# A change to a kernel

A Trainium2 kernel in raw Bass. Each change is traced through the code before it is run; then its result is given, and at the end why.

## The inputs

From the reference program:

~~~python
kernel_name = 'mk_decoder_preln_d1_seqx_r8_2e1750'
~~~

The reference program's inputs, by name, type and shape:

~~~text
x: float32 [16, 128, 256]
ctx_512: float32 [16, 128, 64]
L0_attn_Wq: float32 [256, 256]
L0_attn_Wk: float32 [256, 64]
L0_attn_Wv: float32 [256, 64]
L0_attn_Wo: float32 [256, 256]
L0_attn_bo: float32 [256]
L0_xattn_q_norm_w: float32 [256]
L0_xattn_k_norm_w: float32 [64]
L0_xattn_w_out: float32 [256, 256]
L0_ffn_router_w: float32 [256, 8]
L0_ffn_w1: float32 [8, 256, 1024]
L0_ffn_w2: float32 [8, 512, 256]
L0_ffn_w_gate: float32 [256, 1024]
L0_ffn_w_up: float32 [256, 1024]
L0_ffn_w_down: float32 [1024, 256]
~~~

## The kernel

This version passes the check below. Parts that the changes do not touch are left out, as marked.

~~~python
from contextlib import ExitStack
import numpy as np
import concourse.bass as bass
from concourse import mybir
ALU = mybir.AluOpType
ACT = mybir.ActivationFunctionType
AX = mybir.AxisListType
F32 = mybir.dt.float32
F32R = mybir.dt.float32r
BF16 = mybir.dt.bfloat16
F16 = mybir.dt.float16
I32 = mybir.dt.int32
P = 128
D = 256
HEADS, GROUPS, HD = 16, 4, 16
KVD = GROUPS * HD
QKV = D + 2 * KVD
EPS = 1e-5
SCALE = 1.0 / HD ** 0.5
MASKED = -1e30
EXPERTS, INTER, TOPK = 8, 512, 2
SHARED = 2 * INTER
KT = D // P
# ... lines 24 to 29 left out
KV = 2 * GROUPS
HALF = HEADS // 2
# ... lines 32 to 34 left out
def constants(B, TILES):
# ... lines 36 to 40 left out
    squares = np.stack([ident, causal, earlier, first], 1).astype(np.float32)
# ... lines 42 to 44 left out
    rope = np.stack([cos, sin], 1).astype(np.float32)
# ... lines 46 to 48 left out
    lanes = np.broadcast_to(row, (P, row.size)).copy()
    token = P * np.arange(B)[None, :] + t[:, None]
    row_ids = (TOPK * token[:, None, :] + np.arange(TOPK)[None, :, None]).astype(np.int32)
    return squares, rope, lanes, row_ids
def decoder_layer(nc, a, out):
    x, ctx_512 = a["x"], a["ctx_512"]
    B = x.shape[0]
# ... lines 56 to 64 left out
    L_ONES = L_CARRY + EXPERTS * B
# ... lines 66 to 71 left out
    tokens = sb("tokens", [P, B, D], F32)
# ... lines 73 to 77 left out
    rt_hi = sb("rt_hi", [P, KT, D], F32R)
    rt_lo = sb("rt_lo", [P, KT, D], F32R)
    squares = sb("squares", [P, 4, P], F32)
    identity, earlier_fp = squares[:, 0], squares[:, 2]
    lane = sb("lane", [P, L_ONES + EXPERTS], F32)
# ... lines 83 to 86 left out
    minus_half = sb("minus_half", [P, B], F32)
# ... lines 88 to 94 left out
    wproj_hi = sb("wproj_hi", [P, 2, KT, D], F32R)
    wproj_lo = sb("wproj_lo", [P, 2, KT, D], F32R)
    bias_hi = sb("bias_hi", [P, D], F32R)
    bias_lo = sb("bias_lo", [P, D], F32R)
    first_row = sb("first_row", [P, P], F32R)
    raw = sb("raw", [P, KT * 2 * SHARED + FT * 2 * D], F32)
    raw_qkv = sb("raw_qkv", [P, KT, QKV], F32)
    raw_proj = sb("raw_proj", [P, 2, KT, D], F32)
    raw_bias = sb("raw_bias", [P, D], F32)
    raw_router = sb("raw_router", [P, KT, EXPERTS], F32)
    mask_bf = sb("mask_bf", [P, 4, P], BF16)
    ident_bf = sb("ident_bf", [P, P], BF16)
    rope = sb("rope", [P, 2, HD], F32)
    norm_w = sb("norm_w", [P, D + KVD], F32)
    cos_w = sb("cos_w", [P, D + KVD], F32)
    sin_w = sb("sin_w", [P, D + KVD], F32)
    cross_kv = sb("cross_kv", [P, B, KV, BLOCK], BF16)
    stack = [sb(f"stack{s}", [P, HEADS + KV, BLOCK], BF16) for s in range(2)]
    remainder = [sb(f"remainder{a}", [P, QKV], F32) for a in range(2)]
    cross_stack = sb("cross_stack", [P, HEADS, BLOCK], BF16)
    q_fp = sb("q_fp", [P, D], F32)
    q_sin = sb("q_sin", [P, D], F32)
    qT = [sb(f"qT{a}", [P, HEADS, P], BF16) for a in range(2)]
    kT = [sb(f"kT{a}", [P, GROUPS, P], BF16) for a in range(2)]
# ... lines 119 to 122 left out
    heads = [sb(f"heads{a}", [P, HEADS, HD], F32) for a in range(2)]
    denom = [sb(f"denom{a}", [P, HEADS], F32) for a in range(2)]
    mixed = [sb(f"mixed{a}", [P, HEADS, HD], F32) for a in range(2)]
    ctx_sb = sb("ctx_sb", [P, B, KVD], F32)
    k_rstd = sb("k_rstd", [P, B], F32)
    empty_rows = sb("empty_rows", [P, ROW], F32)
    phase_a.close()
    kv_fp = raw[:, 0:B * 2 * KVD].rearrange("p (b n) -> p b n", b=B)
    kv_a = raw[:, B * 2 * KVD:2 * B * 2 * KVD].rearrange("p (b n) -> p b n", b=B)
    kv_b = raw[:, 2 * B * 2 * KVD:3 * B * 2 * KVD].rearrange("p (b n) -> p b n", b=B)
# ... lines 133 to 178 left out
    psum_a = ExitStack()
    ps_scores = psum_a.enter_context(nc.psum_tensor("ps_scores", [P, HALF, P], F32))
    ps_probs = psum_a.enter_context(nc.psum_tensor("ps_probs", [P, HALF, P], F32))
    ps_stack = psum_a.enter_context(nc.psum_tensor("ps_stack", [P, HALF, P], BF16))
    ps_heads = psum_a.enter_context(nc.psum_tensor("ps_heads", [P, 512], F32))
    ps_proj = psum_a.enter_context(nc.psum_tensor("ps_proj", [P, 512], F32))
    ps_actT = psum_a.enter_context(nc.psum_tensor("ps_actT", [P, 4, P], F32))
    psum_a.close()
    psum_c = ExitStack()
    ps_gu = [psum_c.enter_context(nc.psum_tensor(f"ps_gu{u}", [P, 2, INTER], F32)) for u in range(2)]
    ps_hT = psum_c.enter_context(nc.psum_tensor("ps_hT", [P, FT, P], F32))
    ps_y = psum_c.enter_context(nc.psum_tensor("ps_y", [P, 512], F32))
    ps_router = psum_c.enter_context(nc.psum_tensor("ps_router", [P, 512], F32))
    ps_xT = psum_c.enter_context(nc.psum_tensor("ps_xT", [P, 4, P], F32))
    psum_c.close()
# ... lines 194 to 201 stand in the diff
        "filled", "hi_made", "lo_made", "kv_step", "kv_var", "kv_pow", "kv_src", "kv_h", "kv_r", "kv_m", "kv_l"])
    shared_hi, shared_lo, a_ends, b_ends = map(sem, ["shared_hi", "shared_lo", "a_ends", "b_ends"])
    def each(names, n):
        return [[sem(f"{name}{i}") for i in range(n)] for name in names]
    stats_done, moments_done, var_eps, rstd_done, xn_done = each(
        ["stats_done", "moments_done", "var_eps", "rstd_done", "xn_done"], 2)
    act_turned, act_hi_done, act_lo_done, projected, proj_read = each([
        "act_turned", "act_hi_done", "act_lo_done", "projected", "proj_read"], 3)
    parts_h, parts_m, parts_l, stack_turned, stack_kept = each([
        "parts_h", "parts_m", "parts_l", "stack_turned", "stack_kept"], 2)
    q_rest, rope_step, q_done = map(sem, ["q_rest", "rope_step", "q_done"])
    scored, max_done, shifted, exp_done, probs_turned, prob_hi_done, prob_lo_done = each([
        "scored", "max_done", "shifted", "exp_done", "probs_turned", "prob_hi_done", "prob_lo_done"], 2)
    heads_done, heads_summed, heads_read, mixed_done = each([
        "heads_done", "heads_summed", "heads_read", "mixed_done"], 2)
    b_stats, b_moments, b_var, b_rstd, b_xn, b_kept = map(sem, ["b_stats", "b_moments", "b_var", "b_rstd", "b_xn", "b_kept"])
    b_turned, b_hi, b_lo, b_routed, b_logits = map(sem, ["b_turned", "b_hi", "b_lo", "b_routed", "b_logits"])
    b_gu, b_silu, b_gated, b_hturned, b_hhi, b_hlo, b_down, b_added = map(
        sem, ["b_gu", "b_silu", "b_gated", "b_hturned", "b_hhi", "b_hlo", "b_down", "b_added"])
    ones_made, r_step, r_exp, r_in, r_ranked, r_ready, r_meta = map(
        sem, ["ones_made", "r_step", "r_exp", "r_in", "r_ranked", "r_ready", "r_meta"])
    r_sent, experts_loaded, ids_loaded = map(sem, ["r_sent", "experts_loaded", "ids_loaded"])
    c_loaded = [sem(f"c_loaded{u}") for u in range(FLIGHT)]
    c_stored = [sem(f"c_stored{u}") for u in range(FLIGHT)]
    c_turned, c_kept, c_gu, c_silu, c_gated, c_hturned, c_hkept, c_down, c_scaled = map(sem, [
        "c_turned", "c_kept", "c_gu", "c_silu", "c_gated", "c_hturned", "c_hkept", "c_down", "c_scaled"])
    pairs_loaded = [sem(f"pairs_loaded{c}") for c in range(QUARTERS)]
    pairs_added, result_stored = sem("pairs_added"), sem("result_stored")
# ... lines 230 to 244 left out
    def phase_b_tensor(pe):
# ... lines 246 to 251 left out
        def route(b, s):
            pe.wait_ge(b_lo, b + 2)
            pe.wait_ge(b_logits, b + 1)
            for t in range(KT):
                mm = three_products(pe, ps_router[:, 0:D], actT_hi[s][:, t], actT_lo[s][:, t],
                                    rt_hi[:, t], rt_lo[:, t], t == 0, t == KT - 1)
# ... lines 258 to 300 left out
    def phase_b_scalar(act):
        S = nc.scalar
        def keep_row(b, s):
            act.wait_ge(b_xn, b + 1)
            S.copy(rows[:, bass.ds(b, 1), 0:D], xn[s][:].unsqueeze(1)).then_inc(b_kept, 1)
        def act_hi(b, s):
            act.wait_ge(b_turned, b + 1)
            S.copy(actT_hi[s][:], ps_xT[:, 0:KT]).then_inc(b_hi, 1)
        def gate(b, c):
            act.wait_ge(b_gu, b_unit(b, c) + 1)
            S.activation(silu[c][:], ps_gu[c][:, 0], ACT.Silu).then_inc(b_silu, 1)
        def hidden_hi(b, c):
            act.wait_ge(b_hturned, b_unit(b, c) + 1)
            S.copy(hT_hi[c][:], ps_hT[:]).then_inc(b_hhi, 1)
# ... lines 315 to 327 left out
    def phase_b_vector(dve):
        V = nc.vector
        def stats(b, s):
            V.bn_stats(bstats[:, s], tokens[:, bass.ds(b, 1), :]).then_inc(b_stats, 1)
            wait_alone(dve, b_stats, b + 1)
            V.bn_aggr(moments[:, s], bstats[:, s]).then_inc(b_moments, 1)
        def normalise(b, s, turned):
# ... lines 335 to 337 left out
            V.tensor_scalar(xn[s][:].unsqueeze(1), tokens[:, bass.ds(b, 1), :], moments[:, s, 0:1], rstd[:, s],
                            ALU.subtract, ALU.mult).then_inc(b_xn, 1)
        def act_lo(b, s):
            dve.wait_ge(b_hi, b + 1)
            V.tensor_tensor(actT_lo[s][:], ps_xT[:, 0:KT], actT_hi[s][:].bitcast(F32), ALU.subtract).then_inc(b_lo, 1)
        def keep_logits(b):
            dve.wait_ge(b_routed, b + 1)
            V.tensor_copy(logits[:, bass.ds(b, 1), :], ps_router[:, 0:EXPERTS].unsqueeze(1)).then_inc(b_logits, 1)
        def gated(b, c):
            dve.wait_ge(b_silu, b_unit(b, c) + 1)
            V.tensor_tensor(silu[c][:], silu[c][:], ps_gu[c][:, 1], ALU.mult).then_inc(b_gated, 1)
        def hidden_lo(b, c):
            dve.wait_ge(b_hhi, b_unit(b, c) + 1)
            V.tensor_tensor(hT_lo[c][:], ps_hT[:], hT_hi[c][:].bitcast(F32), ALU.subtract).then_inc(b_hlo, 1)
        def add(b):
            dve.wait_ge(b_down, b + 1)
            V.tensor_tensor(tokens[:, bass.ds(b, 1), :], tokens[:, bass.ds(b, 1), :], ps_y[:, 0:D].unsqueeze(1),
                            ALU.add).then_inc(b_added, 1)
        def step(b, s, following):
# ... lines 357 to 368 left out
            add(b)
# ... lines 370 to 380 left out
    def phase_b_pool(pool):
        G = nc.gpsimd
        def scale(b, s):
            wait_alone(pool, b_moments, b + 1)
            G.tensor_scalar(variance[:, s], moments[:, s, 1:2], EPS, None, ALU.add).then_inc(b_var, 1)
            pool.wait_ge(b_var, b + 1)
            G.tensor_tensor(rstd[:, s], variance[:, s], minus_half[:, 0:1], ALU.pow).then_inc(b_rstd, 1)
        pool.wait_ge(proj_read[2], A_OVER)
        with pool.Fori(0, PAIRS) as it:
            for s in range(2):
                scale(2 * it + s, s)
    def routing_vector(dve):
        V = nc.vector
        done = 0
        def then(ins):
            nonlocal done
            ins.then_inc(r_step, 1)
            done += 1
            dve.wait_ge(r_step, done)
        def over_experts(v):
            return v.unsqueeze(2).to_broadcast([P, B, EXPERTS])
        priority = lane[:, L_PRIORITY:L_FULL].unsqueeze(1).to_broadcast([P, B, EXPERTS])
        dve.wait_ge(b_logits, B + 1)
        V.memset(ones_bf[:], 1.0).then_inc(ones_made, 1)
        then(V.tensor_copy(earlier_bf[:], earlier_fp))
        source = logits
        for k in range(TOPK):
            then(V.tensor_reduce(best[k][:], source[:], AX.X, ALU.max))
            then(V.tensor_tensor(hit[:], source[:], over_experts(best[k][:]), ALU.is_ge))
            then(V.tensor_tensor(hit[:], hit[:], priority, ALU.mult))
            then(V.tensor_reduce(top_priority[:], hit[:], AX.X, ALU.max))
            then(V.tensor_tensor(pick[k][:], hit[:], over_experts(top_priority[:]), ALU.is_ge))
            if k == 0:
                then(V.scalar_tensor_tensor(masked_logits[:], pick[0][:], -3e38, logits[:], ALU.mult, ALU.add))
                source = masked_logits
        then(V.tensor_tensor(ratio[:], best[1][:], best[0][:], ALU.subtract))
        V.tensor_tensor(chosen[:], pick[0][:], pick[1][:], ALU.add).then_inc(r_in, 1)
        dve.wait_ge(r_exp, 1)
        then(V.tensor_scalar(weight[0][:], ratio[:], 1.0, None, ALU.add))
        then(V.reciprocal(weight[0][:], weight[0][:]))
        then(V.tensor_tensor(weight[1][:], ratio[:], weight[0][:], ALU.mult))
# ... lines 422 to 426 left out
        then(V.tensor_tensor_scan(flat(upto[:]), lane[:, L_CARRY:L_ONES], flat(place[:]), 0.0, ALU.mult, ALU.add))
        full = lane[:, L_FULL:L_IOTA].unsqueeze(1).to_broadcast([P, EXPERTS, B])
        then(V.tensor_tensor(begun[:], upto[:, :, B - 1:B].to_broadcast([P, EXPERTS, B]), full, ALU.is_gt))
        then(V.tensor_reduce(n_tiles[:], begun[:], AX.X, ALU.add))
        then(V.tensor_scalar(n_tiles[:], n_tiles[:], 1.0, None, ALU.max))
        then(V.tensor_tensor_scan(end_tile[:], lane[:, L_ONES:], n_tiles[:], 0.0, ALU.mult, ALU.add))
        then(V.tensor_tensor(start_row[:], end_tile[:], n_tiles[:], ALU.subtract))
        then(V.tensor_scalar(start_row[:], start_row[:], float(P), None, ALU.mult))
        then(V.tensor_tensor(place[:], upto[:], place[:], ALU.subtract))
        then(V.tensor_tensor(place[:], place[:], ranks, ALU.add))
        then(V.tensor_tensor(place[:], place[:], start_row[:].unsqueeze(2).to_broadcast([P, EXPERTS, B]), ALU.add))
        for k in range(TOPK):
            then(V.tensor_tensor(hit[:], pick[k][:], place[:].rearrange("p e b -> p b e"), ALU.mult))
            then(V.tensor_reduce(where_fp[k][:], hit[:], AX.X, ALU.add))
            then(V.tensor_copy(where[k][:], where_fp[k][:]))
        ends = end_tile[:].unsqueeze(1).to_broadcast([P, TILES, EXPERTS])
        tiles = lane[:, L_IOTA:L_CARRY].unsqueeze(2).to_broadcast([P, TILES, EXPERTS])
        then(V.tensor_tensor(passed[:], ends, tiles, ALU.is_le))
        then(V.tensor_reduce(tile_expert_fp[:], passed[:], AX.X, ALU.add))
# ... lines 446 to 479 left out
    def phase_c_sync(sp):
        sp.wait_ge(r_sent, 16 * B * TOPK)
        for u in range(FLIGHT):
            sp.dma_start(tile_in[u][:], dispatched[u * P:(u + 1) * P, :]).then_inc(c_loaded[u], 16)
        with sp.Fori(1, TILES // FLIGHT) as it:
            for u in range(FLIGHT):
                sp.wait_ge(c_stored[u], 16 * it)
                sp.dma_start(tile_in[u][:], dispatched[bass.ds((FLIGHT * it + u) * P, P), :]).then_inc(c_loaded[u], 16)
# ... lines 488 to 534 left out
    def phase_c_scalar(act):
        S = nc.scalar
        def step(i, u, r, e, following):
            act.wait_ge(c_gu, i + 1)
            S.activation(silu[u % 2][:], ps_gu[u % 2][:, 0], ACT.Silu).then_inc(c_silu, 1)
        over_tiles(act, step)
    def phase_c_vector(dve):
        V = nc.vector
# ... lines 543 to 547 left out
        def gated(i, u):
            dve.wait_ge(c_silu, i + 1)
            V.tensor_tensor(silu[u % 2][:], silu[u % 2][:], ps_gu[u % 2][:, 1], ALU.mult).then_inc(c_gated, 1)
# ... lines 551 to 553 left out
        def scale(i, u):
            dve.wait_ge(c_down, i + 1)
            V.tensor_scalar(tile_out[u][:], ps_y[:, 0:D], tile_in[u][:, WEIGHT:WEIGHT + 1], None, ALU.mult).then_inc(c_scaled, 1)
# ... lines 557 to 567 left out
        for c in range(QUARTERS):
            dve.wait_ge(pairs_loaded[c], 16)
            for k in range(TOPK):
                mine = tokens[:, c * QB:(c + 1) * QB]
                V.tensor_tensor(mine, mine, products[:, c, :, k], ALU.add).then_inc(pairs_added, 1)
# ... lines 573 to 580 left out
    def exists(element):
        return 0 <= element < B
    def over_iterations(engine, iteration):
        for nb in range(-1, 3):
# ... lines 585 to 588 left out
        for nb in range(B - 1, B + 3):
            iteration(nb, nb)
    def unit_at(b, nb, i):
# ... lines 592 to 594 left out
        return (a, b - 2 * a, nb - 2 * a, i % 2) if exists(nb - 2 * a) else None
# ... lines 596 to 603 left out
            engine.wait_ge(semaphores[a], 2 * e + u + 1)
    STACKS = [(0, 0, 2), (1, -2, 0), (1, -2, 1), (1, -2, 2), (0, 1, 0), (0, 1, 1)]
    PROJECTIONS = [(1, -1), (0, 1), (2, -3)]
    def user_before(order, now, b, nb):
        i = order.index(now)
        for back in range(1, 2 * len(order)):
            who = order[(i - back) % len(order)]
            turns = -((i - back) // len(order))
            if exists(nb - turns + who[1]):
                return who, b - turns + who[1]
        return None, None
    flat_gu = [w[:].rearrange("p k u g n -> p (k u g n)") for w in (wgu_hi, wgu_lo)]
    flat_d = [w[:].rearrange("p u k n -> p (u k n)") for w in (wd_hi, wd_lo)]
    n_gu, n_d = KT * 2 * SHARED // B, FT * 2 * D // B
    SHARES = [(flat_gu[0], raw_gu, n_gu), (flat_d[0], raw_d, n_d)]
# ... lines 619 to 637 stand in the diff
        sp.wait_ge(kv_l, 1)
        gu = raw_gu.rearrange("p (k u g n) -> p k u g n", k=KT, u=2, g=2)
        for k in range(KT):
            for g, w in enumerate(("w_gate", "w_up")):
                sp.dma_start(gu[:, k, :, g], a[w][k * P:(k + 1) * P].rearrange("p (u n) -> p u n", u=2)).then_inc(shared_loaded, 16)
        sp.dma_start(raw_d.rearrange("p (k n) -> p k n", n=D), a["w_down"].rearrange("(k p) n -> p k n", p=P)).then_inc(shared_loaded, 16)
        sp.wait_ge(proj_read[2], A_OVER)
        sp.wait_ge(shared_lo, 2 * B)
        for e in range(EXPERTS):
            sp.dma_start(w1_sb[:, e], a["w1"][e].rearrange("(k p) (g n) -> p k g n", p=P, g=2)).then_inc(experts_loaded, 16)
            sp.dma_start(w2_sb[:, e], a["w2"][e].rearrange("(k p) n -> p k n", p=P)).then_inc(experts_loaded, 16)
        sp.wait_ge(b_added, B_OVER)
        sp.dma_start(row_id_sb[:], a["row_ids"]).then_inc(ids_loaded, 16)
        phase_c_sync(sp)
        for u in range(FLIGHT):
            sp.wait_ge(c_stored[u], 16 * (TILES // FLIGHT))
        for c in range(QUARTERS):
            sp.dma_start(products[:, c].rearrange("p b k n -> p b (k n)"), combined.rearrange("(c b p k) n -> c p b (k n)", c=QUARTERS, p=P, k=TOPK)[c]).then_inc(pairs_loaded[c], 16)
        for c in range(QUARTERS):
            sp.wait_ge(pairs_added, TOPK * (c + 1))
            sp.dma_start(out[c * QB:(c + 1) * QB].rearrange("b t d -> t b d"), tokens[:, c * QB:(c + 1) * QB]).then_inc(result_stored, 16)
        sp.wait_ge(result_stored, 16 * QUARTERS)
# ... lines 660 to 664 left out
    def _(pe):
# ... lines 666 to 675 left out
        def project(k, b, nb):
# ... lines 677 to 686 left out
            else:
                if k == 1:
                    pe.matmul(ps_proj[:, 0:D], first_row[:], bias_hi[:], start=True, stop=False)
                    pe.matmul(ps_proj[:, 0:D], first_row[:], bias_lo[:], start=False, stop=False)
                for t in range(KT):
                    mm = three_products(pe, ps_proj[:, 0:D], actT_hi[s][:, t], actT_lo[s][:, t],
                                        wproj_hi[:, k - 1, t], wproj_lo[:, k - 1, t],
                                        k == 2 and t == 0, t == KT - 1)
            mm.then_inc(projected[k], 1)
        def turn_stack(a, offset, g, b, nb):
            if not exists(nb + offset):
# ... lines 698 to 704 left out
            first, n = ((HEADS, GROUPS), (0, HALF), (HALF, HALF))[g]
            for h in range(n):
                if a == 0:
                    src = stack[(nb + offset) % 2][:, first + h, 2:BLOCK]
                elif g == 0:
# ... lines 710 to 736 left out
            for n in range(HALF):
                mm = pe.transpose(ps_probs[:, n], prob[u][:, n], identity)
            mm.then_inc(probs_turned[a], 1)
        def mix(b, nb, i):
            unit = unit_at(b, nb, i)
            if not unit:
                return
            a, e, ne, u = unit
            wait_unit(pe, prob_lo_done, unit)
            wait_unit(pe, heads_read, unit_before(b, nb, i))
            for n in range(HALF):
                group = GROUPS + (HALF * u + n) // 4
                v = stack[ne % 2][:, HEADS + group, 1:1 + VCOLS] if a == 0 else cross_kv[:, bass.ds(e, 1), group, 1:1 + VCOLS]
                dst = ps_heads[:, n * VCOLS:(n + 1) * VCOLS]
                pe.matmul(dst, prob_hi[u][:, n], v, start=True, stop=False)
# ... lines 752 to 757 stand in the diff
            if exists(nb - 1):
                turn_heads(1, b - 1)
            mix(b, nb, -2)
            turn_stack(1, -2, 0, b, nb)
            score(b, nb, 1)
            turn_probs(b, nb, 0)
            if exists(nb - 1):
                project(1, b, nb)
            if exists(nb + 1):
                turn_tokens(b + 1)
            mix(b, nb, -1)
            turn_stack(1, -2, 1, b, nb)
            if exists(nb + 1):
                project(0, b, nb)
            score(b, nb, 2)
            turn_probs(b, nb, 1)
            turn_stack(1, -2, 2, b, nb)
            if exists(nb - 3):
                turn_heads(2, b - 3)
            mix(b, nb, 0)
            score(b, nb, 3)
            turn_probs(b, nb, 2)
            if exists(nb - 3):
                project(2, b, nb)
# ... lines 782 to 789 stand in the diff
        phase_c_tensor(pe)
    @block.vector
    def _(dve):
        V = nc.vector
        V.memset(minus_half[:], -0.5).then_inc(filled, 1)
        V.memset(empty_rows[:, 0:ROW_ID], 0.0).then_inc(empty_made, 1)
        V.memset(empty_rows[:, ROW_ID:ROW].bitcast(I32), NO_ROW).then_inc(empty_made, 1)
        V.memset(cross_kv[:, :, :, 0:2], 1.0).then_inc(filled, 1)
        for s in range(2):
# ... lines 799 to 844 stand in the diff
            wait_alone(dve, stats_done[a], e + 1)
            V.bn_aggr(moments[:, a], bstats[:, a]).then_inc(moments_done[a], 1)
        def normalise(a, e):
            dve.wait_ge(rstd_done[a], e + 1)
            V.tensor_scalar(xn[a][:].unsqueeze(1), tokens[:, bass.ds(e, 1), :], moments[:, a, 0:1], rstd[:, a],
                            ALU.subtract, ALU.mult).then_inc(xn_done[a], 1)
        def act_lo(k, e):
            dve.wait_ge(act_hi_done[k], e + 1)
            V.tensor_tensor(actT_lo[k % 2][:], ps_actT[:, 0:KT], actT_hi[k % 2][:].bitcast(F32), ALU.subtract).then_inc(act_lo_done[k], 1)
        def add_projected(k, e):
            dve.wait_ge(projected[k], e + 1)
            mine = tokens[:, bass.ds(e, 1), :]
            V.tensor_tensor(mine, mine, ps_proj[:, 0:D].unsqueeze(1), ALU.add).then_inc(proj_read[k], 1)
        def take_remainder(e, s):
            dve.wait_ge(parts_h[0], e + 1)
            V.tensor_tensor(remainder[0][:].rearrange("p (h n) -> p h n", n=HD),
                            ps_proj[:, 0:QKV].rearrange("p (h n) -> p h n", n=HD),
                            stack[s][:, :, 2:2 + HD], ALU.subtract).then_inc(proj_read[0], 1)
        def shift(b, nb, i):
# ... lines 864 to 868 left out
            V.tensor_reduce(row_max[u][:], ps_scores[:], AX.X, ALU.max).then_inc(max_done[a], 1)
            wait_unit(dve, max_done, unit)
            V.tensor_tensor(prob[u][:], ps_scores[:], row_max[u][:].unsqueeze(2).to_broadcast([P, HALF, P]),
                            ALU.subtract).then_inc(shifted[a], 1)
        def probs_lo(b, nb, i):
# ... lines 874 to 878 left out
            V.tensor_tensor(prob_lo[u][:], ps_probs[:], prob_hi[u][:], ALU.subtract).then_inc(prob_lo_done[a], 1)
        def sum_parts(b, nb, i):
# ... lines 881 to 886 left out
            V.tensor_reduce(heads[a][:, HALF * u:HALF * (u + 1)],
                            o[:, :, 1:].rearrange("p h (c d) -> p h d c", c=3), AX.X, ALU.add).then_inc(heads_summed[a], 1)
            V.reciprocal(denom[a][:, HALF * u:HALF * (u + 1)], o[:, :, 0]).then_inc(heads_read[a], 1)
        def finish_heads(a, e):
            dve.wait_ge(heads_summed[a], 2 * e + 2)
            dve.wait_ge(heads_read[a], 2 * e + 2)
            V.tensor_tensor(mixed[a][:], heads[a][:], denom[a][:].unsqueeze(2).to_broadcast([P, HEADS, HD]),
                            ALU.mult).then_inc(mixed_done[a], 1)
        def iteration(b, nb):
            if exists(nb + 1):
                norm_stats(0, b + 1)
            shift(b, nb, 0)
            if exists(nb + 1):
                norm_moments(0, b + 1)
            probs_lo(b, nb, -1)
            if exists(nb - 1):
                act_lo(1, b - 1)
# ... lines 904 to 909 stand in the diff
            if exists(nb + 1):
                act_lo(0, b + 1)
            if exists(nb - 1):
                wait_alone(dve, proj_read[1], b)
                norm_stats(1, b - 1)
            probs_lo(b, nb, 0)
# ... lines 916 to 921 stand in the diff
            if exists(nb + 1):
                take_remainder(b + 1, (nb + 1) % 2)
            probs_lo(b, nb, 1)
            if exists(nb - 1):
                normalise(1, b - 1)
# ... lines 927 to 932 stand in the diff
            if exists(nb - 3):
# ... lines 934 to 939 stand in the diff
        routing_vector(dve)
        phase_c_vector(dve)
# ... lines 942 to 968 stand in the diff
        def in_slots(blocks):
            return blocks[:, :, 2:].rearrange("p h (c n) -> p h c n", n=HD)
        def high_parts_self(e, s):
            act.wait_ge(projected[0], e + 1)
            q = ps_proj[:, 0:D].rearrange("p (h n) -> p h n", n=HD)
            kv = ps_proj[:, D:QKV].rearrange("p (h n) -> p h n", n=HD)
            in_kv, in_q = in_slots(stack[s][:, HEADS:]), in_slots(stack[s][:, 0:HEADS])
            S.copy(in_kv[:, :, 0::3], kv.unsqueeze(2).to_broadcast([P, KV, 2, HD]))
            S.copy(in_kv[:, :, 5], kv)
            S.copy(in_q[:, :, 0:3], q.unsqueeze(2).to_broadcast([P, HEADS, 3, HD])).then_inc(parts_h[0], 1)
        def middle_parts_self(e, s):
            act.wait_ge(proj_read[0], e + 1)
            r = remainder[0][:].rearrange("p (h n) -> p h n", n=HD)
            in_kv, in_q = in_slots(stack[s][:, HEADS:]), in_slots(stack[s][:, 0:HEADS])
            S.copy(in_kv[:, :, 1::3], r[:, HEADS:].unsqueeze(2).to_broadcast([P, KV, 2, HD]))
            S.copy(in_q[:, :, 3:5], r[:, 0:HEADS].unsqueeze(2).to_broadcast([P, HEADS, 2, HD])).then_inc(parts_m[0], 1)
        def high_parts_cross(e):
            act.wait_ge(q_done, e + 1)
            q = q_fp[:].rearrange("p (h n) -> p h n", n=HD)
            S.copy(in_slots(cross_stack)[:, :, 0:3], q.unsqueeze(2).to_broadcast([P, HEADS, 3, HD])).then_inc(parts_h[1], 1)
        def middle_parts_cross(e):
            act.wait_ge(q_rest, e + 1)
            r = remainder[1][:, 0:D].rearrange("p (h n) -> p h n", n=HD)
            S.copy(in_slots(cross_stack)[:, :, 3:5], r.unsqueeze(2).to_broadcast([P, HEADS, 2, HD])).then_inc(parts_m[1], 1)
        def keep_stack(a, offset, g, b, nb):
            if not exists(nb + offset):
                return
            act.wait_ge(stack_turned[a], 3 * (b + offset) + g + 1)
            if g == 0:
                S.copy(kT[a][0:STACK], ps_stack[0:STACK, 0:GROUPS]).then_inc(stack_kept[a], 1)
            else:
                S.copy(qT[a][0:STACK, HALF * (g - 1):HALF * g], ps_stack[0:STACK]).then_inc(stack_kept[a], 1)
        def exponentials(b, nb, i):
# ... lines 1002 to 1006 left out
            S.activation(prob[u][:], prob[u][:], ACT.Exp, scale=SCALE).then_inc(exp_done[a], 1)
        def probs_hi(b, nb, i):
            unit = unit_at(b, nb, i)
            if not unit:
                return
            a, _, _, u = unit
            wait_unit(act, probs_turned, unit)
            S.copy(prob_hi[u][:], ps_probs[:]).then_inc(prob_hi_done[a], 1)
        def share(b, nb):
            if nb == 0:
                act.wait_ge(shared_loaded, 16 * 5)
            for hi, src, n in SHARES:
                S.copy(hi[:, bass.ds(n * b, n)], src[:, bass.ds(n * b, n)]).then_inc(shared_hi, 1)
        def iteration(b, nb):
            keep_stack(0, 0, 2, b, nb)
            probs_hi(b, nb, -1)
            if exists(nb - 1):
                act_hi(1, b - 1)
            exponentials(b, nb, 0)
# ... lines 1026 to 1038 stand in the diff
            keep_stack(1, -2, 2, b, nb)
            exponentials(b, nb, 2)
            if exists(nb - 3):
# ... lines 1042 to 1047 stand in the diff
            exponentials(b, nb, 3)
            if exists(nb - 1):
                high_parts_cross(b - 1)
        over_iterations(act, iteration)
        phase_b_scalar(act)
        routing_scalar(act)
        phase_c_scalar(act)
# ... lines 1055 to 1065 stand in the diff
            pool.wait_ge(var_eps[a], e + 1)
            G.tensor_tensor(rstd[:, a], variance[:, a], minus_half[:, 0:1], ALU.pow).then_inc(rstd_done[a], 1)
        def low_parts(a, e, blocks):
            pool.wait_ge(parts_m[a], e + 1)
            r = remainder[a][:].rearrange("p (h n) -> p h n", n=HD)
            if a == 0:
                kv = blocks[:, HEADS:]
                G.tensor_tensor(kv[:, :, 2 + 2 * HD:2 + 3 * HD], r[:, HEADS:], kv[:, :, 2 + 4 * HD:2 + 5 * HD], ALU.subtract)
            q = blocks[:, 0:HEADS]
            G.tensor_tensor(q[:, :, 2 + 5 * HD:2 + 6 * HD], r[:, 0:HEADS], q[:, :, 2 + 4 * HD:2 + 5 * HD], ALU.subtract).then_inc(parts_l[a], 1)
        def rotate(e):
            pool.wait_ge(xn_done[1], e + 1)
            G.tensor_tensor(q_fp[:], xn[1][:], cos_w[:, 0:D], ALU.mult).then_inc(rope_step, 1)
            half = lambda v: v.rearrange("p (h t e) -> p h t e", t=2, e=HD // 2)
            G.tensor_tensor(half(q_sin[:]), half(xn[1][:])[:, :, ::-1, :], half(sin_w[:, 0:D]), ALU.mult).then_inc(rope_step, 1)
            pool.wait_ge(rope_step, 2 * e + 2)
            G.tensor_tensor(q_fp[:], q_fp[:], q_sin[:], ALU.add).then_inc(q_done, 1)
        def rest_of_q(e):
            pool.wait_ge(parts_h[1], e + 1)
            G.tensor_tensor(remainder[1][:, 0:D].rearrange("p (h n) -> p h n", n=HD),
                            q_fp[:].rearrange("p (h n) -> p h n", n=HD),
                            cross_stack[:, :, 2:2 + HD], ALU.subtract).then_inc(q_rest, 1)
        def share(b):
            pool.wait_ge(shared_hi, 2 * b + 2)
            for lo, hi, src, n in LOW_SHARES:
                G.tensor_tensor(lo[:, bass.ds(n * b, n)], src[:, bass.ds(n * b, n)],
                                hi[:, bass.ds(n * b, n)].bitcast(F32), ALU.subtract).then_inc(shared_lo, 1)
        def iteration(b, nb):
            if exists(nb + 1):
# ... lines 1095 to 1106 stand in the diff
        over_iterations(pool, iteration)
        phase_b_pool(pool)
        routing_pool(pool)
        phase_c_pool(pool)
    block.__exit__(None, None, None)
    sems.close()
    top.close()
_INS = {"x": "x", "ctx_512": "ctx_512", "wq": "L0_attn_Wq", "wk": "L0_attn_Wk", "wv": "L0_attn_Wv", "wo": "L0_attn_Wo",
        "bo": "L0_attn_bo", "q_norm": "L0_xattn_q_norm_w", "k_norm": "L0_xattn_k_norm_w",
        "w_out_t": "L0_xattn_w_out", "router": "L0_ffn_router_w", "w1": "L0_ffn_w1", "w2": "L0_ffn_w2",
        "w_gate": "L0_ffn_w_gate", "w_up": "L0_ffn_w_up", "w_down": "L0_ffn_w_down"}
def kernel(**inputs):
    import concourse.bacc as bacc
    from concourse.bass_utils import run_bass_kernel_spmd
    arrays = {}
# ... lines 1122 to 1124 left out
    B = arrays["x"].shape[0]
    tiles = B * TOPK + EXPERTS
    arrays["squares"], arrays["rope"], arrays["lanes"], arrays["row_ids"] = constants(B, tiles)
# ... lines 1128 to 1134 left out
~~~

## The check

Each version is built for the chip and then run in the instruction-level simulator with its race detector on. The run must end, and the outputs must be finite and agree with the reference within bounds. A version can fail by a data race, a semaphore race, a deadlock, NaN or inf, wrong values, a read of memory that it has not written, or a refusal by the build. The simulator fills memory that was never written with NaN and refuses most reads of bytes that still belong to an earlier tile.

## Change 1, to the kernel above

~~~diff
--- before.py
+++ after.py
@@ -194,8 +194,8 @@
     sems = ExitStack()
     def sem(name):
         return sems.enter_context(nc.semaphore(name))
-    x_loaded, consts_loaded, attn_loaded, ctx_loaded, shared_loaded = map(
-        sem, ["x_loaded", "consts_loaded", "attn_loaded", "ctx_loaded", "shared_loaded"])
+    squares_loaded, x_loaded, rest_loaded, qkv_loaded, consts_loaded, attn_loaded, ctx_loaded, shared_loaded = map(
+        sem, ["squares_loaded", "x_loaded", "rest_loaded", "qkv_loaded", "consts_loaded", "attn_loaded", "ctx_loaded", "shared_loaded"])
     empty_made, emptied = sem("empty_made"), sem("emptied")
     filled_act, unread = sem("filled_act"), sem("unread")
     filled, hi_made, lo_made, kv_step, kv_var, kv_pow, kv_src, kv_h, kv_r, kv_m, kv_l = map(sem, [
@@ -619,19 +619,20 @@
     LOW_SHARES = [(flat_gu[1], flat_gu[0], raw_gu, n_gu), (flat_d[1], flat_d[0], raw_d, n_d)]
     @block.sync
     def _(sp):
-        sp.dma_start(squares[:], a["squares"]).then_inc(consts_loaded, 16)
-        sp.dma_start(lane[:], a["lanes"]).then_inc(consts_loaded, 16)
+        sp.dma_start(squares[:], a["squares"]).then_inc(squares_loaded, 16)
+        sp.dma_start(tokens[:, 0:2], x[0:2].rearrange("b t d -> t b d")).then_inc(x_loaded, 16)
+        for w, c0, n in (("wq", 0, D), ("wk", D, KVD), ("wv", D + KVD, KVD)):
+            sp.dma_start(raw_qkv[:, :, c0:c0 + n], a[w].rearrange("(k p) n -> p k n", p=P)).then_inc(qkv_loaded, 16)
+        sp.dma_start(ctx_sb[:], ctx_512.rearrange("b t d -> t b d")).then_inc(ctx_loaded, 16)
         sp.dma_start(rope[:], a["rope"]).then_inc(consts_loaded, 16)
         sp.dma_start(norm_w[:, 0:D], a["q_norm"].partition_broadcast(P)).then_inc(consts_loaded, 16)
         sp.dma_start(norm_w[:, D:], a["k_norm"].partition_broadcast(P)).then_inc(consts_loaded, 16)
-        sp.dma_start(tokens[:], x.rearrange("b t d -> t b d")).then_inc(x_loaded, 16)
-        for w, c0, n in (("wq", 0, D), ("wk", D, KVD), ("wv", D + KVD, KVD)):
-            sp.dma_start(raw_qkv[:, :, c0:c0 + n], a[w].rearrange("(k p) n -> p k n", p=P)).then_inc(attn_loaded, 16)
         for i, w in enumerate(("wo", "w_out_t")):
             sp.dma_start(raw_proj[:, i], a[w].rearrange("(k p) n -> p k n", p=P)).then_inc(attn_loaded, 16)
         sp.dma_start(raw_bias[:], a["bo"].partition_broadcast(P)).then_inc(attn_loaded, 16)
         sp.dma_start(raw_router[:], a["router"].rearrange("(k p) n -> p k n", p=P)).then_inc(attn_loaded, 16)
-        sp.dma_start(ctx_sb[:], ctx_512.rearrange("b t d -> t b d")).then_inc(ctx_loaded, 16)
+        sp.dma_start(tokens[:, 2:], x[2:].rearrange("b t d -> t b d")).then_inc(rest_loaded, 16)
+        sp.dma_start(lane[:], a["lanes"]).then_inc(consts_loaded, 16)
         sp.wait_ge(empty_made, 2)
         sp.dma_start(dispatched.rearrange("(t p) n -> p t n", p=P),
                      empty_rows[:].unsqueeze(1).to_broadcast([P, TILES, ROW])).then_inc(emptied, 16)
@@ -752,6 +753,10 @@
                 mm = pe.matmul(dst, prob_lo[u][:, n], v, start=False, stop=True)
             mm.then_inc(heads_done[a], 1)
         def iteration(b, nb):
+            if nb == 1:
+                pe.wait_ge(lo_made, 4)
+            if nb == 2:
+                pe.wait_ge(kv_l, 1)
             score(b, nb, 0)
             turn_stack(0, 0, 2, b, nb)
             turn_probs(b, nb, -1)
@@ -782,8 +787,10 @@
             turn_stack(0, 1, 0, b, nb)
             mix(b, nb, 1)
             turn_stack(0, 1, 1, b, nb)
-        pe.wait_ge(lo_made, 4)
-        pe.wait_ge(kv_l, 1)
+        pe.wait_ge(squares_loaded, 16)
+        pe.wait_ge(lo_made, 1)
+        pe.wait_ge(filled, 6)
+        pe.wait_ge(filled_act, 3)
         over_iterations(pe, iteration)
         phase_b_tensor(pe)
         routing_tensor(pe)
@@ -799,46 +806,68 @@
             V.memset(stack[s][:, :, 0:2], 1.0).then_inc(filled, 1)
         V.memset(rt_hi[:].bitcast(F32), 0.0).then_inc(filled, 1)
         V.memset(rt_lo[:].bitcast(F32), 0.0).then_inc(filled, 1)
-        dve.wait_ge(attn_loaded, 16 * 7)
         dve.wait_ge(filled, 6)
-        dve.wait_ge(hi_made, 4)
+        dve.wait_ge(hi_made, 1)
         V.tensor_tensor(wqkv_lo[:], raw_qkv[:], wqkv_hi[:].bitcast(F32), ALU.subtract).then_inc(lo_made, 1)
-        V.tensor_tensor(wproj_lo[:], raw_proj[:], wproj_hi[:].bitcast(F32), ALU.subtract).then_inc(lo_made, 1)
-        V.tensor_tensor(bias_lo[:], raw_bias[:], bias_hi[:].bitcast(F32), ALU.subtract).then_inc(lo_made, 1)
-        V.tensor_tensor(rt_lo[:, :, 0:EXPERTS], raw_router[:], rt_hi[:, :, 0:EXPERTS].bitcast(F32), ALU.subtract).then_inc(lo_made, 1)
-        dve.wait_ge(consts_loaded, 16 * 5)
-        w_view = norm_w[:].rearrange("p (h n) -> p h n", n=HD)
-        w_swap = norm_w[:].rearrange("p (h t e) -> p h t e", t=2, e=HD // 2)[:, :, ::-1, :]
-        n_heads = HEADS + GROUPS
-        V.tensor_tensor(cos_w[:].rearrange("p (h n) -> p h n", n=HD), w_view,
-                        rope[:, 0:1, :].to_broadcast([P, n_heads, HD]), ALU.mult).then_inc(kv_step, 1)
-        V.tensor_tensor(sin_w[:].rearrange("p (h t e) -> p h t e", t=2, e=HD // 2), w_swap,
-                        rope[:, 1:2, :].rearrange("p o (t e) -> p o t e", t=2).to_broadcast([P, n_heads, 2, HD // 2]),
-                        ALU.mult).then_inc(kv_step, 1)
-        dve.wait_ge(ctx_loaded, 16)
-        V.tensor_tensor(kv_a[:, :, 0:KVD], ctx_sb[:], ctx_sb[:], ALU.mult).then_inc(kv_step, 1)
-        dve.wait_ge(kv_step, 3)
-        V.tensor_reduce(k_rstd[:], kv_a[:, :, 0:KVD], AX.X, ALU.add).then_inc(kv_var, 1)
-        dve.wait_ge(kv_pow, 2)
-        V.tensor_tensor(kv_b[:, :, 0:KVD], ctx_sb[:], k_rstd[:].unsqueeze(2).to_broadcast([P, B, KVD]), ALU.mult).then_inc(kv_step, 1)
-        dve.wait_ge(kv_step, 4)
-        ck = cos_w[:, D:].unsqueeze(1).to_broadcast([P, B, KVD])
-        V.tensor_tensor(kv_a[:, :, 0:KVD], kv_b[:, :, 0:KVD], ck, ALU.mult).then_inc(kv_step, 1)
-        knorm_swapped = kv_b[:, :, 0:KVD].rearrange("p b (g t e) -> p b g t e", g=GROUPS, t=2)[:, :, :, ::-1, :]
-        for g in range(GROUPS):
-            sk = sin_w[:, D + g * HD:D + (g + 1) * HD].rearrange("p (t e) -> p t e", t=2)
-            V.tensor_tensor(kv_a[:, :, KVD + g * HD:KVD + (g + 1) * HD].rearrange("p b (t e) -> p b t e", t=2),
-                            knorm_swapped[:, :, g], sk.unsqueeze(1).to_broadcast([P, B, 2, HD // 2]),
+        def ctx_squares():
+            dve.wait_ge(ctx_loaded, 16)
+            V.tensor_tensor(kv_a[:, :, 0:KVD], ctx_sb[:], ctx_sb[:], ALU.mult).then_inc(kv_step, 1)
+            dve.wait_ge(kv_step, 1)
+            V.tensor_reduce(k_rstd[:], kv_a[:, :, 0:KVD], AX.X, ALU.add).then_inc(kv_var, 1)
+        def rotary_weights():
+            dve.wait_ge(consts_loaded, 16 * 3)
+            w_view = norm_w[:].rearrange("p (h n) -> p h n", n=HD)
+            w_swap = norm_w[:].rearrange("p (h t e) -> p h t e", t=2, e=HD // 2)[:, :, ::-1, :]
+            n_heads = HEADS + GROUPS
+            V.tensor_tensor(cos_w[:].rearrange("p (h n) -> p h n", n=HD), w_view,
+                            rope[:, 0:1, :].to_broadcast([P, n_heads, HD]), ALU.mult).then_inc(kv_step, 1)
+            V.tensor_tensor(sin_w[:].rearrange("p (h t e) -> p h t e", t=2, e=HD // 2), w_swap,
+                            rope[:, 1:2, :].rearrange("p o (t e) -> p o t e", t=2).to_broadcast([P, n_heads, 2, HD // 2]),
                             ALU.mult).then_inc(kv_step, 1)
-        dve.wait_ge(kv_step, 9)
-        V.tensor_tensor(kv_fp[:, :, 0:KVD], kv_a[:, :, 0:KVD], kv_a[:, :, KVD:], ALU.add).then_inc(kv_src, 1)
+        def low_weights():
+            dve.wait_ge(hi_made, 4)
+            V.tensor_tensor(wproj_lo[:], raw_proj[:], wproj_hi[:].bitcast(F32), ALU.subtract).then_inc(lo_made, 1)
+            V.tensor_tensor(bias_lo[:], raw_bias[:], bias_hi[:].bitcast(F32), ALU.subtract).then_inc(lo_made, 1)
+            V.tensor_tensor(rt_lo[:, :, 0:EXPERTS], raw_router[:], rt_hi[:, :, 0:EXPERTS].bitcast(F32), ALU.subtract).then_inc(lo_made, 1)
+        def ctx_cosines():
+            dve.wait_ge(kv_pow, 2)
+            dve.wait_ge(kv_step, 3)
+            V.tensor_tensor(kv_b[:, :, 0:KVD], ctx_sb[:], k_rstd[:].unsqueeze(2).to_broadcast([P, B, KVD]), ALU.mult).then_inc(kv_step, 1)
+            dve.wait_ge(kv_step, 4)
+            ck = cos_w[:, D:].unsqueeze(1).to_broadcast([P, B, KVD])
+            V.tensor_tensor(kv_a[:, :, 0:KVD], kv_b[:, :, 0:KVD], ck, ALU.mult).then_inc(kv_step, 1)
+        def ctx_sines():
+            swapped = kv_b[:, :, 0:KVD].rearrange("p b (g t e) -> p b g t e", g=GROUPS, t=2)[:, :, :, ::-1, :]
+            for g in range(GROUPS):
+                sk = sin_w[:, D + g * HD:D + (g + 1) * HD].rearrange("p (t e) -> p t e", t=2)
+                V.tensor_tensor(kv_a[:, :, KVD + g * HD:KVD + (g + 1) * HD].rearrange("p b (t e) -> p b t e", t=2),
+                                swapped[:, :, g], sk.unsqueeze(1).to_broadcast([P, B, 2, HD // 2]),
+                                ALU.mult).then_inc(kv_step, 1)
+            dve.wait_ge(kv_step, 9)
+            V.tensor_tensor(kv_fp[:, :, 0:KVD], kv_a[:, :, 0:KVD], kv_a[:, :, KVD:], ALU.add).then_inc(kv_src, 1)
         blocks = cross_kv[:].rearrange("p b g n -> p (b g) n")
-        fp = kv_fp.rearrange("p b (g n) -> p (b g) n", n=HD)
         rest = kv_b.rearrange("p b (g n) -> p (b g) n", n=HD)
-        dve.wait_ge(kv_h, 1)
-        V.tensor_tensor(rest, fp, blocks[:, :, 2:2 + HD], ALU.subtract).then_inc(kv_r, 1)
-        dve.wait_ge(kv_m, 1)
-        V.tensor_tensor(blocks[:, :, 2 + 2 * HD:2 + 3 * HD], rest, blocks[:, :, 2 + HD:2 + 2 * HD], ALU.subtract).then_inc(kv_l, 1)
+        def ctx_rest():
+            dve.wait_ge(kv_h, 1)
+            V.tensor_tensor(rest, kv_fp.rearrange("p b (g n) -> p (b g) n", n=HD), blocks[:, :, 2:2 + HD], ALU.subtract).then_inc(kv_r, 1)
+        def ctx_last():
+            dve.wait_ge(kv_m, 1)
+            V.tensor_tensor(blocks[:, :, 2 + 2 * HD:2 + 3 * HD], rest, blocks[:, :, 2 + HD:2 + 2 * HD], ALU.subtract).then_inc(kv_l, 1)
+        def setup_beside(nb, slot):
+            if (nb, slot) == (-1, 1):
+                ctx_squares()
+            elif (nb, slot) == (-1, 3):
+                rotary_weights()
+                low_weights()
+            elif (nb, slot) == (0, 0):
+                dve.wait_ge(rest_loaded, 16)
+                ctx_cosines()
+            elif (nb, slot) == (0, 1):
+                ctx_sines()
+            elif (nb, slot) == (0, 3):
+                ctx_rest()
+            elif (nb, slot) == (1, 2):
+                ctx_last()
         def norm_stats(a, e):
             V.bn_stats(bstats[:, a], tokens[:, bass.ds(e, 1), :]).then_inc(stats_done[a], 1)
         def norm_moments(a, e):
@@ -904,6 +933,7 @@
             sum_parts(b, nb, -2)
             if exists(nb + 1):
                 normalise(0, b + 1)
+            setup_beside(nb, 0)
             shift(b, nb, 1)
             if exists(nb - 1):
                 add_projected(1, b - 1)
@@ -916,6 +946,7 @@
             if exists(nb - 1):
                 norm_moments(1, b - 1)
             sum_parts(b, nb, -1)
+            setup_beside(nb, 1)
             shift(b, nb, 2)
             if exists(nb - 3):
                 finish_heads(1, b - 3)
@@ -927,6 +958,7 @@
             sum_parts(b, nb, 0)
             if exists(nb - 3):
                 act_lo(2, b - 3)
+            setup_beside(nb, 2)
             shift(b, nb, 3)
             probs_lo(b, nb, 2)
             sum_parts(b, nb, 1)
@@ -934,6 +966,7 @@
                 add_projected(2, b - 3)
             if exists(nb):
                 finish_heads(0, b)
+            setup_beside(nb, 3)
         dve.wait_ge(x_loaded, 16)
         over_iterations(dve, iteration)
         phase_b_vector(dve)
@@ -942,27 +975,40 @@
     @block.scalar
     def _(act):
         S = nc.scalar
-        act.wait_ge(consts_loaded, 16 * 5)
+        act.wait_ge(squares_loaded, 16)
         S.copy(ident_bf[:], identity).then_inc(filled_act, 1)
         S.copy(mask_bf[:], squares[:, 1:2].to_broadcast([P, 4, P])).then_inc(filled_act, 1)
         S.copy(first_row[:], squares[:, 3]).then_inc(filled_act, 1)
-        act.wait_ge(attn_loaded, 16 * 7)
+        act.wait_ge(qkv_loaded, 16 * 3)
         S.copy(wqkv_hi[:], raw_qkv[:]).then_inc(hi_made, 1)
-        S.copy(wproj_hi[:], raw_proj[:]).then_inc(hi_made, 1)
-        S.copy(bias_hi[:], raw_bias[:]).then_inc(hi_made, 1)
-        act.wait_ge(filled, 6)
-        S.copy(rt_hi[:, :, 0:EXPERTS], raw_router[:]).then_inc(hi_made, 1)
-        act.wait_ge(ctx_loaded, 16)
-        S.copy(kv_fp[:, :, KVD:], ctx_sb[:]).then_inc(kv_src, 1)
+        def high_weights():
+            act.wait_ge(attn_loaded, 16 * 4)
+            S.copy(wproj_hi[:], raw_proj[:]).then_inc(hi_made, 1)
+            S.copy(bias_hi[:], raw_bias[:]).then_inc(hi_made, 1)
+            act.wait_ge(filled, 6)
+            S.copy(rt_hi[:, :, 0:EXPERTS], raw_router[:]).then_inc(hi_made, 1)
         fp = kv_fp.rearrange("p b (g n) -> p (b g) n", n=HD)
         rest = kv_b.rearrange("p b (g n) -> p (b g) n", n=HD)
         slots = cross_kv[:].rearrange("p b g n -> p (b g) n")[:, :, 2:].rearrange("p r (c n) -> p r c n", n=HD)
         two = lambda v: v.unsqueeze(2).to_broadcast([P, B * KV, 2, HD])
-        act.wait_ge(kv_src, 2)
-        S.copy(slots[:, :, 0::3], two(fp))
-        S.copy(slots[:, :, 5], fp).then_inc(kv_h, 1)
-        act.wait_ge(kv_r, 1)
-        S.copy(slots[:, :, 1::3], two(rest)).then_inc(kv_m, 1)
+        def ctx_values():
+            act.wait_ge(ctx_loaded, 16)
+            S.copy(kv_fp[:, :, KVD:], ctx_sb[:]).then_inc(kv_src, 1)
+        def ctx_high():
+            act.wait_ge(kv_src, 2)
+            S.copy(slots[:, :, 0::3], two(fp))
+            S.copy(slots[:, :, 5], fp).then_inc(kv_h, 1)
+        def ctx_middle():
+            act.wait_ge(kv_r, 1)
+            S.copy(slots[:, :, 1::3], two(rest)).then_inc(kv_m, 1)
+        def setup_beside(nb, slot):
+            if (nb, slot) == (-1, 2):
+                high_weights()
+                ctx_values()
+            elif (nb, slot) == (0, 2):
+                ctx_high()
+            elif (nb, slot) == (1, 1):
+                ctx_middle()
         def act_hi(k, e):
             act.wait_ge(act_turned[k], e + 1)
             S.copy(actT_hi[k % 2][:], ps_actT[:, 0:KT]).then_inc(act_hi_done[k], 1)
@@ -1026,13 +1072,15 @@
             keep_stack(1, -2, 0, b, nb)
             if exists(nb - 2):
                 middle_parts_cross(b - 2)
-            if exists(nb):
-                share(b, nb)
+            if exists(nb - 3):
+                share(b - 3, nb - 3)
+            setup_beside(nb, 0)
             probs_hi(b, nb, 0)
             if exists(nb + 1):
                 act_hi(0, b + 1)
             keep_stack(1, -2, 1, b, nb)
             exponentials(b, nb, 1)
+            setup_beside(nb, 1)
             if exists(nb + 1):
                 high_parts_self(b + 1, (nb + 1) % 2)
             probs_hi(b, nb, 1)
@@ -1042,6 +1090,7 @@
                 act_hi(2, b - 3)
             if exists(nb + 1):
                 middle_parts_self(b + 1, (nb + 1) % 2)
+            setup_beside(nb, 2)
             keep_stack(0, 1, 0, b, nb)
             probs_hi(b, nb, 2)
             keep_stack(0, 1, 1, b, nb)
@@ -1055,11 +1104,12 @@
     @block.gpsimd
     def _(pool):
         G = nc.gpsimd
-        pool.wait_ge(kv_var, 1)
         pool.wait_ge(filled, 6)
-        G.tensor_scalar(k_rstd[:], k_rstd[:], 1.0 / KVD, EPS, ALU.mult, ALU.add).then_inc(kv_pow, 1)
-        pool.wait_ge(kv_pow, 1)
-        G.tensor_tensor(k_rstd[:], k_rstd[:], minus_half[:], ALU.pow).then_inc(kv_pow, 1)
+        def ctx_scale():
+            pool.wait_ge(kv_var, 1)
+            G.tensor_scalar(k_rstd[:], k_rstd[:], 1.0 / KVD, EPS, ALU.mult, ALU.add).then_inc(kv_pow, 1)
+            pool.wait_ge(kv_pow, 1)
+            G.tensor_tensor(k_rstd[:], k_rstd[:], minus_half[:], ALU.pow).then_inc(kv_pow, 1)
         def norm_scale(a, e, mul, add):
             wait_alone(pool, moments_done[a], e + 1)
             G.tensor_scalar(variance[:, a], moments[:, a, 1:2], mul, add, ALU.mult, ALU.add).then_inc(var_eps[a], 1)
@@ -1095,12 +1145,16 @@
                 norm_scale(0, b + 1, 1.0, EPS)
             if exists(nb - 2):
                 low_parts(1, b - 2, cross_stack)
-            if exists(nb):
-                share(b)
+            if exists(nb - 3):
+                share(b - 3)
             if exists(nb - 1):
                 norm_scale(1, b - 1, 1.0 + EPS, EPS * EPS)
             if exists(nb + 1):
                 low_parts(0, b + 1, stack[(nb + 1) % 2])
+            if nb == -1:
+                ctx_scale()
+            if nb == 1:
+                pool.wait_ge(kv_step, 3)
             if exists(nb - 1):
                 rotate(b - 1)
                 rest_of_q(b - 1)
~~~

### Trace

1. Hunks in diff order:
   - Semaphores: adds `squares_loaded`, `rest_loaded` and `qkv_loaded`.
   - SP: the loads are reordered. `tokens` is split into 0:2 (`x_loaded`) and 2: (`rest_loaded`). `lane` goes last, still on `consts_loaded`.
   - PE: waits for `lo_made` 4 and `kv_l` 1 move to nb 1 and nb 2. The entry now waits for `squares_loaded` 16, `lo_made` 1, `filled` 6 and `filled_act` 3.
   - DVE: the setup becomes functions called at (nb, slot), and the `consts_loaded` wait goes from 80 to 48. Four call sites are added.
   - ACT: waits for `squares_loaded` and `qkv_loaded` 48. The high parts become functions, and `share` moves to b - 3.
   - Pool: `k_rstd` scaling moves to the end of nb -1, `share` to b - 3, and a `kv_step` 3 wait is added at nb 1.

2. DVE and ACT before the loop. `filled` receives 1 (`minus_half`), 1 (`cross_kv`), 2 (stacks) and 2 (rt_hi, rt_lo), which is 6. `filled_act` receives 3. ACT issues `wqkv_hi` after `qkv_loaded` 48, and exactly three DMAs count there. DVE then waits for `hi_made` 1 and makes `wqkv_lo`, so `lo_made` is 1. PE's entry waits can all be met.

3. Trip nb = -1, looking for a cycle. DVE runs stats, moments and `normalise(0, 0)`, then `act_lo(0)`, then slot 1 with `ctx_squares` (`kv_step` 1, `kv_var` 1), then `take_remainder(0)`, then slot 3 with `rotary_weights` and `low_weights`. ACT runs `act_hi(0)`, `high_parts_self`, `middle_parts_self`, then slot 2 with `high_weights` (`hi_made` 4) and `ctx_values` (`kv_src` 1). `middle_parts_self` needs `proj_read[0]`, which comes from `take_remainder`, and that precedes DVE's slot 3. Pool runs `norm_scale`, `low_parts(0)` and `ctx_scale`, giving `kv_pow` 2. No cycle appears.

4. Trips nb = 0 and 1. DVE (0,0) needs `kv_pow` 2 and `kv_step` 3, both available. `kv_step` then goes 4 and 5, and (0,1) adds four for 9 and makes `kv_src` 2. ACT (0,2) gives `kv_h`, DVE (0,3) gives `kv_r`, ACT (1,1) gives `kv_m` and DVE (1,2) gives `kv_l`. PE waits for `kv_l` only on entering nb 2. Could DVE (1,2) need PE's nb 2 work? Its position follows `sum_parts(b, nb, 0)`, which serves PE work of nb 1, so the wait is reachable.

5. Is `kv_b` overwritten by `ctx_rest` while the sines still read it? `dve.wait_ge(kv_step, 9)` precedes the `kv_src` increment, and `kv_h` follows `kv_src` 2. The reads are finished by then.

6. Tokens. nb -1 touches element 0 and nb 0 touches element 1, both in the `x_loaded` part. Element 2 is first read at nb 1. `dve.wait_ge(rest_loaded, 16)` at (0,0) comes first, and `rest_loaded` counts one DMA only.

7. The `share` shift. Over nb 3 to B+2, `share(b - 3)` covers elements 0 to B-1, so both `shared_hi` and `shared_lo` still reach 2B. SP loads `raw_gu` and `raw_d` after `kv_l` 1, and five DMAs count on `shared_loaded`, matching 80. The wait sits under `if nb == 0`, now with nb - 3. The value the loop passes for nb is in left-out lines 585 to 588 and cannot be decided here. Is `raw` rewritten while the kv values in it are live? `kv_l` comes from the last reader of `kv_b`. `ctx_middle`'s reads ended before `kv_m`, and the `kv_h` copies ended before `ctx_rest`. `kv_fp` is last read by `ctx_rest`, complete at `kv_r`, which `kv_m` follows.

8. Weights at PE. `project(1)` first runs at nb 1 and reads `wproj_lo` and `bias_lo`. The top of nb 1 waits for `lo_made` 4, the final count. `cross_kv` is read in `turn_stack(1, -2, 0)` from element nb - 2 = 0, with `kv_l` waited at nb 2. `rotate` at nb 1 reads `cos_w` and `sin_w`, and `pool.wait_ge(kv_step, 3)` stands before it.

9. `consts_loaded`. The increments are now rope 16, `norm_w[:, 0:D]` 16, `norm_w[:, D:]` 16 and `lane` 16, so the total is 64. SP issues all four with no wait between the third and the fourth: only `attn_loaded`, `rest_loaded` and `lane` DMA starts stand there. DVE waits `dve.wait_ge(consts_loaded, 16 * 3)`. Does 48 mean that rope and both norm loads have landed? The Trainium skill's DMA page says that completion is not FIFO per issuing engine, and that two DMAs in flight sharing one semaphore can let a threshold pass on the later one's early engine completions. Part of `lane`'s 16 can therefore stand in for a missing part of a `norm_w` load. Issue order closes nothing, since SP does not wait for DVE before issuing `lane`. The wait at 48 can be met by different sets of increments. `norm_w` and `rope` are read right after it.

10. Are the other new partial waits of the same kind? `qkv_loaded` 48 of 48, `attn_loaded` 64 of 64 (wo, w_out_t, bo, router), `ctx_loaded` 16 of 16 and `squares_loaded` 16 of 16 all wait for full totals. Only `consts_loaded` is short.

11. Who waits for `lane`? The removed waits for 80 covered it on ACT and DVE. `routing_vector` reads `lane[:, L_PRIORITY:L_FULL]` after `dve.wait_ge(b_logits, B + 1)`, which comes from DVE's own `keep_logits`. No printed line waits for `consts_loaded` 64. A left-out wait could exist, though the old total was 80, so an unchanged wait at that value would hang. On the printed lines no wait on `consts_loaded` covers the `lane` read, which is met much later in routing. In simulated time `lane` would long have landed, so the values would probably be right.

12. Ranking. The deadlock paths checked close, and so do the buffer reuses in `raw`. The first fault met is the wait at 48 on a semaphore with a fourth, unordered DMA of 16, at nb -1 slot 3. It holds on every schedule because nothing orders `lane`'s increments after the wait. It also leaves the `norm_w` read uncovered, so a data race report is the nearest alternative. The forecast is a semaphore race at `consts_loaded`.

Verdict before the run: it fails with a semaphore race (chance of passing: 10 in 100).

### Result

The version failed with a semaphore race.

~~~text
SemaphoreRace: DVE (I-2988) waits for semaphore $104 consts_loaded >= 48, which can be met by SP (I-97) (incremented it to 16), SP (I-98) (incremented it to 32), SP (I-99) (incremented it to 48) and also by SP (I-98) (incremented it to 32), SP (I-99) (incremented it to 48), SP (I-105) (incremented it to 64): on hardware the wait may pass after either.
~~~

## Trying a fix

Step 9 found it: DVE's `consts_loaded` >= 48 passes on SP I-97, I-98 and I-99, or on I-98, I-99 and I-105, the `lane` load. Step 11's `lane` read belongs to it. `lane` can leave that semaphore and be awaited; `rest_loaded` at 32 does both.

~~~diff
--- before.py
+++ after.py
@@ -633,5 +633,5 @@
         sp.dma_start(raw_router[:], a["router"].rearrange("(k p) n -> p k n", p=P)).then_inc(attn_loaded, 16)
         sp.dma_start(tokens[:, 2:], x[2:].rearrange("b t d -> t b d")).then_inc(rest_loaded, 16)
-        sp.dma_start(lane[:], a["lanes"]).then_inc(consts_loaded, 16)
+        sp.dma_start(lane[:], a["lanes"]).then_inc(rest_loaded, 16)
         sp.wait_ge(empty_made, 2)
         sp.dma_start(dispatched.rearrange("(t p) n -> p t n", p=P),
@@ -861,5 +861,5 @@
                 low_weights()
             elif (nb, slot) == (0, 0):
-                dve.wait_ge(rest_loaded, 16)
+                dve.wait_ge(rest_loaded, 16 * 2)
                 ctx_cosines()
             elif (nb, slot) == (0, 1):
~~~

`consts_loaded` then totals 48 and `rest_loaded` 32, each awaited in full, so no other increments can meet either wait. DVE passes 32 at nb 0, before element 2 and before routing reads `lane`. SP issues both loads without waiting for DVE, so no deadlock follows, and no semaphore is added. The main remaining risk is hidden: the `shared_loaded` wait sits under `nb == 0` and depends on what left-out lines 585 to 588 pass. Chance of passing: 77 in 100.

The patched version passed the check.

The run confirms that nothing else fails the check once `consts_loaded` >= 48 and `rest_loaded` >= 32 are both full totals; the patched version was not run on a chip. The patch cures the fault but orders more than needed: DVE waits for `lane` already at nb 0 slot 0, though its first printed read is in `routing_vector`. Neither hunk was tested alone.

## Why change 1 failed

The rule comes from the message and agrees with the Trainium skill's DMA page: a wait on a semaphore shared by DMAs in flight is sound only if no unordered increment can make up its count. An increment outside the count is safe only when ordered after the wait or after the counted increments; `lane`'s was neither.

Before the change five DMAs counted there and both waits asked for `16 * 5`, the full total, which covered `lane` too.

A chip could be harmed: that page says completion is not FIFO per issuing engine, so `cos_w` and `sin_w` could be built from data that has not landed. No chip run shows it.

The trace in hindsight. The forecast of the trace was right, and step 9 decided it. Step 10's full totals recount correctly: 48, 64, 16 and 16. Step 11 named the `lane` read, which no printed wait on `consts_loaded` covers. The message does not report it; in the patched version `dve.wait_ge(rest_loaded, 16 * 2)` stands before that read. Step 7 left the value behind `if nb == 0` open because of left-out lines; the patched version passes with `share(b - 3, nb - 3)` unchanged, which settles that doubt for the check.

To carry over. When a load is moved later but keeps its semaphore while a wait's count is lowered, list every DMA that raises that semaphore and require the wait to equal their total, or the extra DMA's increment to be ordered after the wait or after the increments that the wait counts. Then find which wait still covers the moved load's readers.
